# A change to a kernel

A Trainium2 kernel in Tile for eight cores. Each change is traced through the code before it is run; then its result is given, and at the end why.

## The inputs

From the reference program:

~~~python
kernel_name = 'mk_rec_standalone_d1_rec_r8_06926e'
_drawn_inputs = setup_float32
def setup_float32(seed: int=0):
    np.random.seed(seed)
    _w = jnp.asarray
    def _rec_inputs():
        import jax
        import jax.numpy as jnp
        _rk = jax.random.key(0)
        r_inputs = -0.000292821 + 1.00034 * jax.random.normal(jax.random.fold_in(_rk, 1), (1024, 32, 64), jnp.float32)
        return r_inputs
    r_inputs = _rec_inputs()
    def _L0_rec_setup():
        import jax, jax.numpy as jnp
        import numpy as np
        B, F_SIZE, DIM = (256, 32, 64)
        LAYER_SIZES = (128, 128)
        def _cin_forward(inputs, Ws, bs):
            batch, _, dim = inputs.shape
            x0 = inputs
            h = inputs
            finals = []
            n_layers = len(Ws)
            for i in range(n_layers):
                H = h.shape[1]
                M = x0.shape[1]
                z = jnp.einsum('bhd,bmd->bhmd', h, x0).reshape(batch, H * M, dim)
                out = jnp.einsum('bcd,oc->bod', z, Ws[i]) + bs[i][None, :, None]
                out = jax.nn.relu(out)
                size = Ws[i].shape[0]
                if i != n_layers - 1:
                    h = out[:, :size // 2, :]
                    finals.append(out[:, size // 2:, :])
                else:
                    finals.append(out)
            result = jnp.concatenate(finals, axis=1)
            return jnp.sum(result, axis=-1)
        key = jax.random.key(0)
        k1, k2, k3 = jax.random.split(key, 3)
        inputs = jax.random.normal(k1, (B, F_SIZE, DIM), dtype=jnp.float32)
        W0 = jax.random.normal(k2, (128, F_SIZE * F_SIZE), dtype=jnp.float32) * 0.03
        b0 = jnp.zeros((128,), dtype=jnp.float32)
        W1 = jax.random.normal(k3, (128, 64 * F_SIZE), dtype=jnp.float32) * 0.03
        b1 = jnp.zeros((128,), dtype=jnp.float32)
        return {'inputs': inputs, 'W0': W0, 'b0': b0, 'W1': W1, 'b1': b1}
    _L0_rec_all = _L0_rec_setup()
    _L0_rec_in = {k: v for k, v in _L0_rec_all.items() if k in ('W0', 'b0', 'W1', 'b1')}
    del _L0_rec_all
    return {'r_inputs': r_inputs, 'L0_rec_W0': _L0_rec_in['W0'], 'L0_rec_b0': _L0_rec_in['b0'], 'L0_rec_W1': _L0_rec_in['W1'], 'L0_rec_b1': _L0_rec_in['b1']}
def setup_float32(seed=0):
    import zlib
    import numpy as np
    out = dict(_drawn_inputs(seed))
    spreads = {'L0_rec_b0': (0.0, 0.1), 'L0_rec_b1': (0.0, 0.1)}
    factors = {}
    for name, (base, spread) in spreads.items():
        noise = np.random.default_rng([zlib.crc32(name.encode()), seed]).standard_normal(out[name].shape)
        drawn = base * np.exp(spread * noise) if base else spread * noise
        out[name] = jnp.asarray(drawn.astype(out[name].dtype))
    for name, factor in factors.items():
        out[name] = (out[name] * factor).astype(out[name].dtype)
    return out
def setup_inputs():
    return {k: jnp.asarray(v).astype(jnp.bfloat16) for k, v in setup_float32(0).items()}
~~~

## The kernel

This version passes the check below.

~~~python
from concourse import mybir
import concourse.bass as bass
BF = mybir.dt.bfloat16
F32 = mybir.dt.float32
AF = mybir.ActivationFunctionType
ALU = mybir.AluOpType
SG = 2048
NSG = 4
GROUPS = [(0, 512), (512, 512), (1024, 1024)] + [(1024 * k, 1024) for k in range(2, 7)] + [(7168, 512), (7680, 512)]
EARLY = 6144 // 64
def input_shard_spec():
    return {"r_inputs": (("core_a", "core_b", "hbm"), None, None)}
def kernel(tc, ins, outs):
    nc = tc.nc
    x, W0, b0, W1, b1 = (ins[k] for k in ("r_inputs", "L0_rec_W0", "L0_rec_b0", "L0_rec_W1", "L0_rec_b1"))
    out = outs[0]
    PS = bass.MemoryType.PSUM
    xd = nc.dram_tensor("xd", [48, 128, 64], BF)
    with (
        tc.tile_pool(name="const", bufs=1) as const,
        tc.tile_pool(name="xp", bufs=3) as xp,
        tc.tile_pool(name="ap", bufs=3) as apool,
        tc.tile_pool(name="zp", bufs=4) as zp,
        tc.tile_pool(name="ps", bufs=1, space=PS) as ps,
    ):
        def view(base, off, dims):
            return bass.AP(base.tensor, base.offset + off, [list(base.ap[0])] + [list(d) for d in dims])
        flat = xd[:, :, :].rearrange("m b d -> m (b d)")
        def src(row, dims, n, col):
            return bass.AP(flat.tensor, flat.offset + row * 8192 + col, [[8192 * s, c] for s, c in dims] + [[1, n]])
        xt = {}
        U = const.tile([128, 8192], BF, name="U")
        def alloc_x(k):
            xt[k] = dict(S=xp.tile([128, 4, SG], BF, name="S"), D=xp.tile([128, 512], BF, name="D"),
                         E=xp.tile([128, 512], BF, name="E"))
        def stage_main(eng, lo, hi):
            eng.dma_start(out=xd[0:32, lo:hi, :], in_=x[lo:hi, :, :].rearrange("b m d -> m b d"))
        def stage_dup(eng, lo, hi):
            eng.dma_start(out=xd[32:48, lo:hi, :], in_=x[lo:hi, 0:16, :].rearrange("b m d -> m b d"))
        def load_u(eng, lo, hi):
            for c in range(4):
                eng.dma_start(out=U[32 * c:32 * c + 32, lo:hi], in_=src(0, [(1, 4), (4, 8)], hi - lo, lo))
        def load_s(eng, lo, hi):
            k = lo // SG
            for t in range(4):
                eng.dma_start(out=xt[k]["S"][:, t, lo - SG * k:hi - SG * k], in_=src(t, [(1, 16), (4, 8)], hi - lo, lo))
        def load_de(eng, k, r0, r1):
            for name, row in (("D", 0), ("E", 16)):
                a = bass.AP(flat.tensor, flat.offset + row * 8192 + SG * k + 512 * r0, [[512, r1 - r0], [8192, 32], [1, 512]])
                eng.dma_start(out=xt[k][name][32 * r0:32 * r1, :], in_=a)
        wh = const.tile([128, 48, 32], BF, name="wh")
        w1s = const.tile([128, 64, 32], BF, name="w1s")
        bias16 = const.tile([128, 2], BF, name="bias16")
        bias = const.tile([128, 2], F32, name="bias")
        ones = const.tile([128, 128], BF, name="ones")
        ident = const.tile([128, 128], BF, name="ident")
        def prologue():
            alloc_x(0)
            stage_main(nc.sync, 0, 8)
            stage_dup(nc.scalar, 0, 8)
            nc.scalar.dma_start(out=wh[:, 0:32, :], in_=W0[:, :].rearrange("o (h m) -> o h m", m=32))
            nc.vector.memset(ones[:], 1.0)
            nc.gpsimd.affine_select(out=ident[:], in_=ones[:], pattern=[[-1, 128]], base=0, channel_multiplier=1,
                                    compare_op=ALU.is_equal, fill=0.0)
            nc.gpsimd.dma_start(out=bias16[:, 0:1], in_=b0[:].unsqueeze(1))
            stage_main(nc.gpsimd, 8, 32)
            stage_dup(nc.gpsimd, 8, 32)
            nc.gpsimd.dma_start(out=w1s[:], in_=W1[:, :].rearrange("o (h m) -> o h m", m=32))
            nc.gpsimd.dma_start(out=bias16[:, 1:2], in_=b1[:].unsqueeze(1))
            stage_main(nc.gpsimd, 32, 64)
            stage_dup(nc.gpsimd, 32, 64)
            load_u(nc.scalar, 0, 512)
            load_s(nc.sync, 0, 512)
            load_de(nc.sync, 0, 0, 1)
        l0 = const.tile([128, 5, 128], BF, name="l0")
        l1 = const.tile([128, 16, 128], BF, name="l1")
        def weights0():
            wm = const.tile([128, 32, 48], BF, name="wm")
            nc.vector.tensor_copy(wm[:, :, 0:32], wh[:, 0:32, :])
            nc.vector.tensor_copy(wm[:, :, 32:48], wh[:, 0:32, 0:16])
            nc.vector.tensor_copy(wh[:, 32:48, :], wh[:, 0:16, :])
            sp = const.tile([128, 4, 4, 32], BF, name="sp")
            whf = wh[:].rearrange("o h m -> o (h m)")
            wmf = wm[:].rearrange("o h m -> o (h m)")
            for t in range(4):
                nc.vector.tensor_tensor(sp[:, t].rearrange("o c (r a) -> o c r a", a=8), view(wmf, t, [[4, 4], [49, 4], [196, 8]]),
                                        view(whf, 32 * t, [[128, 4], [33, 4], [132, 8]]), op=ALU.add)
            nc.vector.tensor_scalar_mul(sp[:, 0, 0, :], sp[:, 0, 0, :], 0.5)
            spl = const.tile([128, 4, 32], BF, name="spl")
            nc.vector.tensor_copy(spl[:], view(wmf, 16, [[0, 4], [49, 32]]))
            wps = ps.tile([128, 512], F32, name="wps", tag="o10")
            for t in range(4):
                nc.tensor.matmul(wps[:, 128 * t:128 * t + 128], sp[:, t].rearrange("o c r -> o (c r)"), ident[:], start=True, stop=True)
            nc.scalar.copy(l0[:, 0:4, :], wps[:].rearrange("p (j o) -> p j o", o=128))
            wps2 = ps.tile([128, 128], F32, name="wps2", tag="o11")
            nc.tensor.matmul(wps2[:], spl[:].rearrange("o r s -> o (r s)"), ident[:], start=True, stop=True)
            nc.scalar.copy(l0[:, 4, :], wps2[:])
        def weights1():
            w1d = const.tile([128, 64, 48], BF, name="w1d")
            nc.vector.tensor_copy(bias[:, 1:2], bias16[:, 1:2])
            nc.vector.tensor_copy(w1d[:, :, 0:32], w1s[:])
            nc.vector.tensor_copy(w1d[:, :, 32:48], w1s[:, :, 0:16])
            w1f = w1d[:].rearrange("o h m -> o (h m)")
            w1p = const.tile([128, 4, 4, 16, 8], BF, name="w1p")
            for i in range(4):
                nc.gpsimd.tensor_copy(w1p[:, i], view(w1f, 48 * i, [[1, 4], [193, 16], [4, 8]]))
                wq = ps.tile([128, 512], F32, name="wq", tag="o1%d" % (i % 2 + 2))
                for t in range(4):
                    nc.tensor.matmul(wq[:, 128 * t:128 * t + 128], w1p[:, i, t].rearrange("o h m -> o (h m)"), ident[:], start=True, stop=True)
                nc.scalar.copy(l1[:, 4 * i:4 * i + 4, :], wq[:].rearrange("p (j o) -> p j o", o=128))
        s0 = const.tile([128, 128], F32, name="s0")
        s1 = const.tile([128, 128], F32, name="s1")
        def bcast(t, k):
            return t.unsqueeze(1).to_broadcast([128, k, t.shape[1]])
        acc0 = {}
        Aof = {}
        def left(k, r0=0, r1=4):
            if r0 == 0:
                acc0[k] = [ps.tile([128, 512], F32, name="o0%d" % r, tag="o0%d" % r) for r in range(4)]
            zl = zp.tile([128, 512], BF, name="zl", tag="zl", bufs=2)
            nc.vector.tensor_mul(zl[0:32 * r1, :], xt[k]["D"][0:32 * r1, :], xt[k]["E"][0:32 * r1, :])
            for r in range(r0, r1):
                nc.tensor.matmul(acc0[k][r][:], l0[32 * r:32 * r + 32, 4, :], zl[32 * r:32 * r + 32, :], start=True, stop=False)
        def layer0(g):
            c0, n = GROUPS[g]
            k, off = c0 // SG, c0 % SG
            S = xt[k]["S"]
            o = acc0[k][off // 512:(off + n) // 512]
            z = zp.tile([128, 4, n], BF, name="z0", tag="z")
            for t in range(0, 4, 1024 // n):
                e = t + 1024 // n
                if e - t == 1:
                    nc.vector.tensor_mul(z[:, t, :], U[:, c0:c0 + n], S[:, t, off:off + n])
                else:
                    nc.vector.tensor_mul(z[:, t:e, :], bcast(U[:, c0:c0 + n], e - t), S[:, t:e, off:off + n])
            for t in range(4):
                for c in range(n // 512):
                    nc.tensor.matmul(o[c][:], l0[:, t, :], z[:, t, 512 * c:512 * c + 512], start=False, stop=(t == 3))
            hr = apool.tile([128, n], BF, name="hr", tag="hr")
            if g == 0:
                nc.vector.tensor_copy(bias[:, 0:1], bias16[:, 0:1])
                nc.vector.tensor_scalar(hr[0:64, :], o[0][0:64, :], bias[0:64, 0:1], 0.0, op0=ALU.add, op1=ALU.max)
                ho = apool.tile([128, n], BF, name="junk", tag="junk")
            else:
                ho = hr
            for j in range(n // 64):
                b = c0 // 64 + j
                nc.scalar.activation(ho[:, 64 * j:64 * j + 64], o[j // 8][:, 64 * (j % 8):64 * (j % 8) + 64], AF.Relu,
                                     bias=bias[:, 0:1], accum_out=s0[:, b:b + 1])
            A = []
            for i in range(4):
                a = apool.tile([128, n], BF, name="A%d" % i, tag="A%d" % i)
                nc.sync.dma_start(out=a[:], in_=hr[i:64:4, :].unsqueeze(1).to_broadcast([16, 8, n]))
                A.append(a)
            Aof[g] = A
        turn = [0]
        def layer1(g):
            c0, n = GROUPS[g]
            k, off = c0 // SG, c0 % SG
            S = xt[k]["S"]
            A = Aof.pop(g)
            nb = n // 512
            last = g == len(GROUPS) - 1
            o = []
            for c in range(nb):
                o.append(ps.tile([128, 512], F32, name="o1", tag="o1%d" % (turn[0] % 4)))
                turn[0] += 1
            junk = apool.tile([128, n], BF, name="junk", tag="junk")
            for i in range(4):
                z = zp.tile([128, 3, n], BF, name="z1", tag="z")
                zq = zp.tile([128, n], BF, name="zq", tag="zq", bufs=4)
                nc.gpsimd.tensor_mul(zq[:], A[i][:], S[:, 3, off:off + n])
                if g == 0:
                    for t in range(3):
                        nc.vector.tensor_mul(z[:, t, :], A[i][:], S[:, t, off:off + n])
                else:
                    nc.vector.tensor_mul(z[:], bcast(A[i][:], 3), S[:, 0:3, off:off + n])
                for t in range(4):
                    for c in range(nb):
                        rhs = (z[:, t, :] if t < 3 else zq[:])[:, 512 * c:512 * c + 512]
                        nc.tensor.matmul(o[c][:], l1[:, 4 * i + t, :], rhs, start=(i == 0 and t == 0), stop=(i == 3 and t == 3))
            nbat = n // 64
            na = nbat // 2 if last else nbat
            b = c0 // 64
            for j in range(na):
                nc.scalar.activation(junk[:, 64 * j:64 * j + 64], o[j // 8][:, 64 * (j % 8):64 * (j % 8) + 64], AF.Relu,
                                     bias=bias[:, 1:2], accum_out=s1[:, b + j:b + j + 1])
            if last:
                jf = const.tile([128, 4, 64], F32, name="jf")
                nc.vector.tensor_scalar(jf[:], o[0][:, 64 * na:512].rearrange("p (b d) -> p b d", d=64), bias[:, 1:2], 0.0,
                                        op0=ALU.add, op1=ALU.max)
                nc.vector.reduce_sum(s1[:, b + na:b + nbat], jf[:], axis=mybir.AxisListType.X)
        def ship(lo, hi):
            k = hi - lo
            s0b = const.tile([128, k], BF, name="s0b%d" % lo)
            s1b = const.tile([128, k], BF, name="s1b%d" % lo)
            fp = ps.tile([128, 192], F32, name="fp", tag="o00")
            mine = const.tile([k, 192], BF, name="mine%d" % lo)
            every = const.tile([k, 8, 192], BF, name="every%d" % lo)
            nc.vector.tensor_copy(s0b[64:128, :], s0[64:128, lo:hi])
            nc.tensor.matmul(fp[0:k, 0:64], s0b[64:128, :], ident[64:128, 64:128], start=True, stop=True)
            nc.vector.tensor_copy(s1b[:], s1[:, lo:hi])
            nc.tensor.matmul(fp[0:k, 64:192], s1b[:], ident[:], start=True, stop=True)
            nc.vector.tensor_copy(mine[:], fp[0:k, :])
            with tc.collective(replica_groups=[list(range(8))], shared_outs=[every[:]], sems=1) as cc:
                (recv,) = cc.sems
                cc.remote_dma_broadcast_einops(every[:], mine[:], remote_sem=recv, repeat="R p f -> S p R f")
                cc.wait_inc(recv, 16, acquire=[every[:]])
            nc.sync.dma_start(out=out.rearrange("(r p) f -> p r f", r=8)[lo:hi], in_=every[:])
        sched = tc.manual_schedule(engines={mybir.EngineType.PE, mybir.EngineType.DVE, mybir.EngineType.Activation,
                                            mybir.EngineType.Pool, mybir.EngineType.SP})
        with sched:
            prologue()
            weights0()
            left(0, 0, 1)
            load_u(nc.sync, 512, SG)
            load_s(nc.sync, 512, 1024)
            layer0(0)
            load_de(nc.sync, 0, 1, 4)
            left(0, 1, 4)
            layer0(1)
            load_s(nc.sync, 1024, SG)
            weights1()
            layer1(0)
            alloc_x(1)
            load_u(nc.sync, SG, 2 * SG)
            load_s(nc.sync, SG, 2 * SG)
            load_de(nc.sync, 1, 0, 4)
            stage_main(nc.gpsimd, 64, 128)
            stage_dup(nc.gpsimd, 64, 128)
            layer0(2)
            layer1(1)
            left(1)
            layer0(3)
            alloc_x(2)
            load_u(nc.sync, 2 * SG, 4 * SG)
            load_s(nc.sync, 2 * SG, 3 * SG)
            load_de(nc.sync, 2, 0, 4)
            layer0(4)
            layer1(2)
            left(2)
            layer0(5)
            layer1(3)
            layer0(6)
            alloc_x(3)
            load_s(nc.sync, 3 * SG, 4 * SG)
            load_de(nc.sync, 3, 0, 4)
            layer1(4)
            left(3)
            layer0(7)
            layer1(5)
            layer0(8)
            layer1(6)
            layer0(9)
            layer1(7)
            ship(0, EARLY)
            layer1(8)
            layer1(9)
            ship(EARLY, 128)
~~~

## The check

Each version is built for the chip and then run in the instruction-level simulator with its race detector on. The run must end, and the outputs must be finite and agree with the reference within bounds. A version can fail by a data race, a semaphore race, a deadlock, NaN or inf, wrong values, a read of memory that it has not written, or a refusal by the build. The simulator fills memory that was never written with NaN and refuses most reads of bytes that still belong to an earlier tile. Tile gives a tile its slot at its first write; tiles of one tag take their slots in the order in which the code first writes them, while other ready work may be reordered; a deadlock over slots is found when the kernel is built.

## Change 1, to the kernel above

~~~diff
--- before.py
+++ after.py
@@ -18,7 +18,7 @@
     xd = nc.dram_tensor("xd", [48, 128, 64], BF)
     with (
         tc.tile_pool(name="const", bufs=1) as const,
-        tc.tile_pool(name="xp", bufs=3) as xp,
+        tc.tile_pool(name="xp", bufs=2) as xp,
         tc.tile_pool(name="ap", bufs=3) as apool,
         tc.tile_pool(name="zp", bufs=4) as zp,
         tc.tile_pool(name="ps", bufs=1, space=PS) as ps,
@@ -28,11 +28,9 @@
         flat = xd[:, :, :].rearrange("m b d -> m (b d)")
         def src(row, dims, n, col):
             return bass.AP(flat.tensor, flat.offset + row * 8192 + col, [[8192 * s, c] for s, c in dims] + [[1, n]])
-        xt = {}
         U = const.tile([128, 8192], BF, name="U")
-        def alloc_x(k):
-            xt[k] = dict(S=xp.tile([128, 4, SG], BF, name="S"), D=xp.tile([128, 512], BF, name="D"),
-                         E=xp.tile([128, 512], BF, name="E"))
+        S = const.tile([128, 4, 8192], BF, name="S")
+        DE = {}
         def stage_main(eng, lo, hi):
             eng.dma_start(out=xd[0:32, lo:hi, :], in_=x[lo:hi, :, :].rearrange("b m d -> m b d"))
         def stage_dup(eng, lo, hi):
@@ -40,38 +38,71 @@
         def load_u(eng, lo, hi):
             for c in range(4):
                 eng.dma_start(out=U[32 * c:32 * c + 32, lo:hi], in_=src(0, [(1, 4), (4, 8)], hi - lo, lo))
-        def load_s(eng, lo, hi):
-            k = lo // SG
-            for t in range(4):
-                eng.dma_start(out=xt[k]["S"][:, t, lo - SG * k:hi - SG * k], in_=src(t, [(1, 16), (4, 8)], hi - lo, lo))
-        def load_de(eng, k, r0, r1):
+        def load_s(eng, lo, hi, ts=range(4)):
+            for t in ts:
+                eng.dma_start(out=S[:, t, lo:hi], in_=src(t, [(1, 16), (4, 8)], hi - lo, lo))
+        def load_de(eng, k):
+            DE[k] = []
             for name, row in (("D", 0), ("E", 16)):
-                a = bass.AP(flat.tensor, flat.offset + row * 8192 + SG * k + 512 * r0, [[512, r1 - r0], [8192, 32], [1, 512]])
-                eng.dma_start(out=xt[k][name][32 * r0:32 * r1, :], in_=a)
+                tl = xp.tile([128, 512], BF, name=name)
+                a = bass.AP(flat.tensor, flat.offset + row * 8192 + SG * k, [[512, 4], [8192, 32], [1, 512]])
+                eng.dma_start(out=tl[:], in_=a)
+                DE[k].append(tl)
         wh = const.tile([128, 48, 32], BF, name="wh")
         w1s = const.tile([128, 64, 32], BF, name="w1s")
         bias16 = const.tile([128, 2], BF, name="bias16")
         bias = const.tile([128, 2], F32, name="bias")
-        ones = const.tile([128, 128], BF, name="ones")
+        ones = const.tile([128, 512], BF, name="ones")
+        zero = const.tile([32, 152], BF, name="zero")
         ident = const.tile([128, 128], BF, name="ident")
+        selS = const.tile([32, 152], BF, name="selS")
+        selU = const.tile([32, 128], BF, name="selU")
+        X0 = const.tile([32, SG], BF, name="X0")
+        def load_x0(eng, lo, hi):
+            eng.dma_start(out=X0[:, 64 * lo:64 * hi].rearrange("m (b d) -> m b d", d=64),
+                          in_=x[lo:hi, :, :].rearrange("b m d -> m b d"))
         def prologue():
-            alloc_x(0)
-            stage_main(nc.sync, 0, 8)
-            stage_dup(nc.scalar, 0, 8)
+            load_x0(nc.sync, 0, 8)
             nc.scalar.dma_start(out=wh[:, 0:32, :], in_=W0[:, :].rearrange("o (h m) -> o h m", m=32))
+            stage_main(nc.sync, 0, 32)
+            stage_dup(nc.scalar, 0, 32)
+            load_x0(nc.sync, 8, 32)
+            nc.vector.memset(zero[:], 0.0)
             nc.vector.memset(ones[:], 1.0)
-            nc.gpsimd.affine_select(out=ident[:], in_=ones[:], pattern=[[-1, 128]], base=0, channel_multiplier=1,
+            jp = [[-1, 19], [-4, 8]]
+            nc.gpsimd.affine_select(out=selS[:], in_=zero[:], pattern=jp, base=0, channel_multiplier=1,
+                                    compare_op=ALU.not_equal, fill=1.0)
+            nc.gpsimd.affine_select(out=selS[:], in_=selS[:], pattern=jp, base=32, channel_multiplier=1,
+                                    compare_op=ALU.not_equal, fill=1.0)
+            nc.gpsimd.affine_select(out=selU[:], in_=zero[:, 0:128], pattern=[[0, 4], [-1, 4], [-4, 8]], base=0,
+                                    channel_multiplier=1, compare_op=ALU.not_equal, fill=1.0)
+            nc.gpsimd.affine_select(out=ident[:], in_=ones[:, 0:128], pattern=[[-1, 128]], base=0, channel_multiplier=1,
                                     compare_op=ALU.is_equal, fill=0.0)
+            nc.gpsimd.dma_start(out=w1s[:], in_=W1[:, :].rearrange("o (h m) -> o h m", m=32))
             nc.gpsimd.dma_start(out=bias16[:, 0:1], in_=b0[:].unsqueeze(1))
-            stage_main(nc.gpsimd, 8, 32)
-            stage_dup(nc.gpsimd, 8, 32)
-            nc.gpsimd.dma_start(out=w1s[:], in_=W1[:, :].rearrange("o (h m) -> o h m", m=32))
             nc.gpsimd.dma_start(out=bias16[:, 1:2], in_=b1[:].unsqueeze(1))
-            stage_main(nc.gpsimd, 32, 64)
-            stage_dup(nc.gpsimd, 32, 64)
-            load_u(nc.scalar, 0, 512)
-            load_s(nc.sync, 0, 512)
-            load_de(nc.sync, 0, 0, 1)
+            load_de(nc.gpsimd, 0)
+            load_s(nc.sync, 512, 1024)
+            load_s(nc.sync, 1024, SG)
+        sel = {}
+        def bank(name, tag):
+            return ps.tile([128, 512], F32, name=name, tag=tag)
+        def warm(n):
+            w = bank("warm", "o00")
+            for _ in range(n):
+                nc.tensor.matmul(w[:], ones[:, 0:128], ones[:], start=True, stop=True)
+        def select_u(c, tag):
+            sel["U", c] = bank("selu", tag)
+            nc.tensor.matmul(sel["U", c][:], selU[:], X0[:, 512 * c:512 * c + 512], start=True, stop=True)
+        def select_s():
+            for t in range(4):
+                sel["S", t] = bank("sels", "o1%d" % t)
+                nc.tensor.matmul(sel["S", t][:], selS[:, 8 * t:8 * t + 128], X0[:, 0:512], start=True, stop=True)
+        def keep_u(c):
+            nc.scalar.copy(U[:, 512 * c:512 * c + 512], sel["U", c][:])
+        def keep_s():
+            for t in range(4):
+                nc.scalar.copy(S[:, t, 0:512], sel["S", t][:])
         l0 = const.tile([128, 5, 128], BF, name="l0")
         l1 = const.tile([128, 16, 128], BF, name="l1")
         def weights0():
@@ -88,100 +119,105 @@
             nc.vector.tensor_scalar_mul(sp[:, 0, 0, :], sp[:, 0, 0, :], 0.5)
             spl = const.tile([128, 4, 32], BF, name="spl")
             nc.vector.tensor_copy(spl[:], view(wmf, 16, [[0, 4], [49, 32]]))
-            wps = ps.tile([128, 512], F32, name="wps", tag="o10")
+            wps = ps.tile([128, 512], F32, name="wps", tag="o01")
             for t in range(4):
                 nc.tensor.matmul(wps[:, 128 * t:128 * t + 128], sp[:, t].rearrange("o c r -> o (c r)"), ident[:], start=True, stop=True)
             nc.scalar.copy(l0[:, 0:4, :], wps[:].rearrange("p (j o) -> p j o", o=128))
-            wps2 = ps.tile([128, 128], F32, name="wps2", tag="o11")
+            wps2 = ps.tile([128, 128], F32, name="wps2", tag="o02")
             nc.tensor.matmul(wps2[:], spl[:].rearrange("o r s -> o (r s)"), ident[:], start=True, stop=True)
             nc.scalar.copy(l0[:, 4, :], wps2[:])
-        def weights1():
-            w1d = const.tile([128, 64, 48], BF, name="w1d")
-            nc.vector.tensor_copy(bias[:, 1:2], bias16[:, 1:2])
+        w1d = const.tile([128, 64, 48], BF, name="w1d")
+        w1p = const.tile([128, 4, 4, 16, 8], BF, name="w1p")
+        def dup1():
             nc.vector.tensor_copy(w1d[:, :, 0:32], w1s[:])
             nc.vector.tensor_copy(w1d[:, :, 32:48], w1s[:, :, 0:16])
-            w1f = w1d[:].rearrange("o h m -> o (h m)")
-            w1p = const.tile([128, 4, 4, 16, 8], BF, name="w1p")
-            for i in range(4):
-                nc.gpsimd.tensor_copy(w1p[:, i], view(w1f, 48 * i, [[1, 4], [193, 16], [4, 8]]))
-                wq = ps.tile([128, 512], F32, name="wq", tag="o1%d" % (i % 2 + 2))
-                for t in range(4):
-                    nc.tensor.matmul(wq[:, 128 * t:128 * t + 128], w1p[:, i, t].rearrange("o h m -> o (h m)"), ident[:], start=True, stop=True)
-                nc.scalar.copy(l1[:, 4 * i:4 * i + 4, :], wq[:].rearrange("p (j o) -> p j o", o=128))
+        def perm1(eng, i):
+            eng.tensor_copy(w1p[:, i], view(w1d[:].rearrange("o h m -> o (h m)"), 48 * i, [[1, 4], [193, 16], [4, 8]]))
+        def weights1(i):
+            wq = bank("wq", "o1%d" % i)
+            for t in range(4):
+                nc.tensor.matmul(wq[:, 128 * t:128 * t + 128], w1p[:, i, t].rearrange("o h m -> o (h m)"), ident[:], start=True, stop=True)
+            nc.scalar.copy(l1[:, 4 * i:4 * i + 4, :], wq[:].rearrange("p (j o) -> p j o", o=128))
         s0 = const.tile([128, 128], F32, name="s0")
         s1 = const.tile([128, 128], F32, name="s1")
         def bcast(t, k):
             return t.unsqueeze(1).to_broadcast([128, k, t.shape[1]])
         acc0 = {}
         Aof = {}
-        def left(k, r0=0, r1=4):
-            if r0 == 0:
-                acc0[k] = [ps.tile([128, 512], F32, name="o0%d" % r, tag="o0%d" % r) for r in range(4)]
+        def left(k):
             zl = zp.tile([128, 512], BF, name="zl", tag="zl", bufs=2)
-            nc.vector.tensor_mul(zl[0:32 * r1, :], xt[k]["D"][0:32 * r1, :], xt[k]["E"][0:32 * r1, :])
-            for r in range(r0, r1):
-                nc.tensor.matmul(acc0[k][r][:], l0[32 * r:32 * r + 32, 4, :], zl[32 * r:32 * r + 32, :], start=True, stop=False)
+            nc.vector.tensor_mul(zl[:], DE[k][0][:], DE[k][1][:])
+            acc0[k] = acc0.get(k, []) + [bank("o0%d" % r, "o0%d" % r) for r in range(len(acc0.get(k, [])), 4)]
+            for r in range(4):
+                first = k > 0 or r > 0
+                nc.tensor.matmul(acc0[k][r][:], l0[32 * r:32 * r + 32, 4, :], zl[32 * r:32 * r + 32, :], start=first, stop=not first)
+        hrs = {}
         def layer0(g):
             c0, n = GROUPS[g]
             k, off = c0 // SG, c0 % SG
-            S = xt[k]["S"]
+            if g == 0:
+                acc0[0] = [bank("o00", "o00")]
             o = acc0[k][off // 512:(off + n) // 512]
             z = zp.tile([128, 4, n], BF, name="z0", tag="z")
-            for t in range(0, 4, 1024 // n):
-                e = t + 1024 // n
-                if e - t == 1:
-                    nc.vector.tensor_mul(z[:, t, :], U[:, c0:c0 + n], S[:, t, off:off + n])
-                else:
-                    nc.vector.tensor_mul(z[:, t:e, :], bcast(U[:, c0:c0 + n], e - t), S[:, t:e, off:off + n])
+            for t in range(4):
+                if g == 0:
+                    nc.vector.tensor_mul(z[:, t, :], U[:, 0:512], sel["S", t][:])
+                elif n == 1024 or g == 1:
+                    nc.vector.tensor_mul(z[:, t, :], U[:, c0:c0 + n], S[:, t, c0:c0 + n])
+                elif t % 2 == 0:
+                    nc.vector.tensor_mul(z[:, t:t + 2, :], bcast(U[:, c0:c0 + n], 2), S[:, t:t + 2, c0:c0 + n])
             for t in range(4):
                 for c in range(n // 512):
-                    nc.tensor.matmul(o[c][:], l0[:, t, :], z[:, t, 512 * c:512 * c + 512], start=False, stop=(t == 3))
-            hr = apool.tile([128, n], BF, name="hr", tag="hr")
+                    nc.tensor.matmul(o[c][:], l0[:, t, :], z[:, t, 512 * c:512 * c + 512], start=(g == 0 and t == 0),
+                                     stop=(g > 0 and t == 3))
+        def evac0(g):
+            c0, n = GROUPS[g]
+            o = acc0[c0 // SG][c0 % SG // 512:(c0 % SG + n) // 512]
             if g == 0:
-                nc.vector.tensor_copy(bias[:, 0:1], bias16[:, 0:1])
-                nc.vector.tensor_scalar(hr[0:64, :], o[0][0:64, :], bias[0:64, 0:1], 0.0, op0=ALU.add, op1=ALU.max)
-                ho = apool.tile([128, n], BF, name="junk", tag="junk")
+                ho = apool.tile([128, n], BF, name="junk", tag="junk", bufs=2)
             else:
-                ho = hr
+                ho = hrs[g] = apool.tile([128, n], BF, name="hr", tag="hr")
             for j in range(n // 64):
                 b = c0 // 64 + j
                 nc.scalar.activation(ho[:, 64 * j:64 * j + 64], o[j // 8][:, 64 * (j % 8):64 * (j % 8) + 64], AF.Relu,
                                      bias=bias[:, 0:1], accum_out=s0[:, b:b + 1])
-            A = []
+        def hr_first():
+            hrs[0] = apool.tile([128, 512], BF, name="hr", tag="hr")
+            nc.vector.tensor_scalar(hrs[0][0:64, :], acc0[0][0][0:64, :], bias[0:64, 0:1], 0.0, op0=ALU.add, op1=ALU.max)
+        def spread(g):
+            n = GROUPS[g][1]
+            Aof[g] = []
             for i in range(4):
                 a = apool.tile([128, n], BF, name="A%d" % i, tag="A%d" % i)
-                nc.sync.dma_start(out=a[:], in_=hr[i:64:4, :].unsqueeze(1).to_broadcast([16, 8, n]))
-                A.append(a)
-            Aof[g] = A
+                nc.sync.dma_start(out=a[:], in_=hrs[g][i:64:4, :].unsqueeze(1).to_broadcast([16, 8, n]))
+                Aof[g].append(a)
         turn = [0]
+        o1 = {}
         def layer1(g):
             c0, n = GROUPS[g]
-            k, off = c0 // SG, c0 % SG
-            S = xt[k]["S"]
             A = Aof.pop(g)
             nb = n // 512
-            last = g == len(GROUPS) - 1
-            o = []
+            o = o1[g] = []
             for c in range(nb):
-                o.append(ps.tile([128, 512], F32, name="o1", tag="o1%d" % (turn[0] % 4)))
+                o.append(bank("o1", "o1%d" % (turn[0] % 4)))
                 turn[0] += 1
-            junk = apool.tile([128, n], BF, name="junk", tag="junk")
             for i in range(4):
                 z = zp.tile([128, 3, n], BF, name="z1", tag="z")
                 zq = zp.tile([128, n], BF, name="zq", tag="zq", bufs=4)
-                nc.gpsimd.tensor_mul(zq[:], A[i][:], S[:, 3, off:off + n])
-                if g == 0:
-                    for t in range(3):
-                        nc.vector.tensor_mul(z[:, t, :], A[i][:], S[:, t, off:off + n])
-                else:
-                    nc.vector.tensor_mul(z[:], bcast(A[i][:], 3), S[:, 0:3, off:off + n])
+                nc.gpsimd.tensor_mul(zq[:], A[i][:], S[:, 3, c0:c0 + n])
+                nc.vector.tensor_mul(z[:], bcast(A[i][:], 3), S[:, 0:3, c0:c0 + n])
                 for t in range(4):
                     for c in range(nb):
                         rhs = (z[:, t, :] if t < 3 else zq[:])[:, 512 * c:512 * c + 512]
                         nc.tensor.matmul(o[c][:], l1[:, 4 * i + t, :], rhs, start=(i == 0 and t == 0), stop=(i == 3 and t == 3))
+        def evac1(g):
+            c0, n = GROUPS[g]
+            o = o1.pop(g)
+            last = g == len(GROUPS) - 1
             nbat = n // 64
             na = nbat // 2 if last else nbat
             b = c0 // 64
+            junk = apool.tile([128, n], BF, name="junk", tag="junk", bufs=2)
             for j in range(na):
                 nc.scalar.activation(junk[:, 64 * j:64 * j + 64], o[j // 8][:, 64 * (j % 8):64 * (j % 8) + 64], AF.Relu,
                                      bias=bias[:, 1:2], accum_out=s1[:, b + j:b + j + 1])
@@ -194,7 +230,7 @@
             k = hi - lo
             s0b = const.tile([128, k], BF, name="s0b%d" % lo)
             s1b = const.tile([128, k], BF, name="s1b%d" % lo)
-            fp = ps.tile([128, 192], F32, name="fp", tag="o00")
+            fp = ps.tile([128, 192], F32, name="fp", tag="o03")
             mine = const.tile([k, 192], BF, name="mine%d" % lo)
             every = const.tile([k, 8, 192], BF, name="every%d" % lo)
             nc.vector.tensor_copy(s0b[64:128, :], s0[64:128, lo:hi])
@@ -211,49 +247,91 @@
                                             mybir.EngineType.Pool, mybir.EngineType.SP})
         with sched:
             prologue()
+            warm(5)
+            select_u(0, "o03")
+            select_s()
+            keep_u(0)
             weights0()
-            left(0, 0, 1)
-            load_u(nc.sync, 512, SG)
-            load_s(nc.sync, 512, 1024)
+            select_u(1, "o01")
+            keep_u(1)
+            nc.vector.tensor_copy(bias[:], bias16[:])
             layer0(0)
-            load_de(nc.sync, 0, 1, 4)
-            left(0, 1, 4)
+            left(0)
+            hr_first()
+            keep_s()
+            spread(0)
+            dup1()
+            select_u(2, "o10")
+            keep_u(2)
+            select_u(3, "o11")
+            keep_u(3)
+            perm1(nc.gpsimd, 0)
             layer0(1)
-            load_s(nc.sync, 1024, SG)
-            weights1()
+            perm1(nc.vector, 1)
+            perm1(nc.gpsimd, 2)
+            perm1(nc.vector, 3)
+            evac0(1)
+            for i in range(4):
+                weights1(i)
+            layer0(2)
+            evac0(0)
+            for lo, hi in ((32, 64), (64, 128)):
+                stage_main(nc.gpsimd, lo, hi)
+                stage_dup(nc.gpsimd, lo, hi)
             layer1(0)
-            alloc_x(1)
+            evac0(2)
+            load_s(nc.sync, SG, 2 * SG)
+            spread(1)
             load_u(nc.sync, SG, 2 * SG)
-            load_s(nc.sync, SG, 2 * SG)
-            load_de(nc.sync, 1, 0, 4)
-            stage_main(nc.gpsimd, 64, 128)
-            stage_dup(nc.gpsimd, 64, 128)
-            layer0(2)
+            load_de(nc.sync, 1)
             layer1(1)
+            evac1(0)
+            spread(2)
+            evac1(1)
             left(1)
             layer0(3)
-            alloc_x(2)
+            evac0(3)
+            load_s(nc.sync, 2 * SG, 3 * SG)
             load_u(nc.sync, 2 * SG, 4 * SG)
-            load_s(nc.sync, 2 * SG, 3 * SG)
-            load_de(nc.sync, 2, 0, 4)
+            load_de(nc.sync, 2)
+            spread(3)
             layer0(4)
+            evac0(4)
             layer1(2)
+            spread(4)
+            evac1(2)
+            load_s(nc.sync, 3 * SG, 4 * SG)
             left(2)
             layer0(5)
+            evac0(5)
+            spread(5)
             layer1(3)
+            evac1(3)
             layer0(6)
-            alloc_x(3)
-            load_s(nc.sync, 3 * SG, 4 * SG)
-            load_de(nc.sync, 3, 0, 4)
+            evac0(6)
+            spread(6)
+            load_de(nc.sync, 3)
             layer1(4)
+            evac1(4)
             left(3)
             layer0(7)
+            evac0(7)
+            spread(7)
             layer1(5)
+            evac1(5)
             layer0(8)
+            layer0(9)
+            evac0(8)
+            evac0(9)
+            spread(8)
+            spread(9)
             layer1(6)
-            layer0(9)
+            evac1(6)
             layer1(7)
+            evac1(7)
             ship(0, EARLY)
             layer1(8)
+            evac1(8)
             layer1(9)
+            evac1(9)
             ship(EARLY, 128)
~~~

### Trace

1. Diff in order.
   - xp goes from 3 to 2 bufs. `S` becomes one const tile [128,4,8192], and D/E become per-k tiles inside `load_de`.
   - `ones` widens to 512 columns. New const tiles are zero, selS, selU and X0.
   - The prologue loads X0 from x, stages batches 0..32, builds the selectors by `affine_select`, and issues `load_de(nc.gpsimd, 0)` and two `load_s`.
   - New PE selections write tags o00 (warm), o03/o01/o10/o11 (U) and o10..o13 (S), with ACT copies `keep_u` and `keep_s`.
   - wps and wps2 move to o01 and o02. weights1 is split into dup1, perm1 (DVE or Pool) and four PE/ACT steps on o10..o13.
   - `left` runs after `layer0(0)`, so the start/stop flags swap on bank o00.
   - layer0 splits into layer0, evac0 and spread; layer1 into layer1 and evac1. junk gets bufs=2 and fp moves to o03.
   - The schedule is rewritten, and ends with `spread(8)`, `spread(9)` ahead of `layer1(6)`.

2. SBUF bytes per partition.
   - Const: U 16384, S 65536, wh 3072, w1s 4096, X0 4096, ones 1024, zero/selS/selU/ident about 1120, l0 1280, l1 4096, wm 3072, sp 1024, spl 256, w1d 6144, w1p 4096, s0+s1 1024, jf 1024, ship tiles 512+768+6144. Total about 124.8 KB.
   - xp 4096; ap 6144+24576+4096 = 34816; zp 4·8192+2048+8192 = 43008.
   - Sum about 206,700 bytes. The Trainium skill's SBUF page gives about 208 KiB usable, which is 212,992. More than 6,000 bytes remain, and rounding small tiles up to 32 bytes costs far less than that.

3. Do the selectors reproduce the DMA layout?
   - selS column 8a+r holds value m−a−4r. `not_equal` keeps zero and fills 1 where m=a+4r; the second pass uses base 32 and fills 1 where m=a+4r−32, keeping earlier ones. The maximum a+4r is 18+28=46, giving row 14.
   - Slice `8*t:8*t+128` covers a from t to t+15, so partition 8a'+r takes row (t+a'+4r) mod 32. `src(t, [(1,16),(4,8)])` reads row t+a'+4r of xd, whose rows 32..47 repeat 0..15. The layouts match.
   - selU column 32c+8a+r selects a+4r, the same as `load_u`. Pattern counts 19·8=152 and 4·4·8=128 equal the tile widths.
   - One 1.0 per column over bf16 data gives exact fp32, so the bf16 copies are exact.

4. Is X0 whole before use? Batches 0..8 fill columns 0..512 and 8..32 fill 512..2048. `select_u(3)` reads 1536..2048, the last written columns. U 0..2048 comes from four `keep_u`, and 2048..8192 from two `load_u`. S 0..512 comes from `keep_s`, 512..2048 from the two prologue loads, then three SG blocks. Every range is written ahead of its reader in code order, and Tile places the waits.

5. Does xd hold the rows read? `load_de(0)` and the early `load_s` read batches 0..32, staged above them. Batches 32..128 are staged on Pool after `evac0(0)` in the code, before `load_s(SG, 2*SG)`.

6. Operand legality. `tensor_mul(z, U, sel["S", t])` has one PSUM input, which VectorE permits. Pool touches only SBUF. perm1's furthest element is 144+3+2895+28=3070, under 3072. Selection matmuls are K=32, M=128, N=512, one bank each.

7. Accumulation flags on o00. layer0(0) issues `start=(g == 0 and t == 0)` and no stop. left(0) gives r=0 `start=False, stop=True`. Nothing else writes o00 between them, and the skill's PSUM page says a start clears only its own bank. For r=1..3, left starts and layer0(1) or layer0(2) stops. hr_first and evac0(0) come after left(0). For k≥1, left starts all four banks as before.

8. PSUM turnover.
   - o00: warm, acc. o01: wps, selu1, acc. o02: wps2, acc. o03: selu0, acc, fp.
   - o10: sels0, selu2, wq0, o1. o11: sels1, selu3, wq1, o1. o12 and o13: sels, wq, o1.
   - ACT order is keep_u0, l0 copies, keep_u1, keep_s, keep_u2, keep_u3, evac0(1), the l1 copies. Each copy frees a bank for a PE write later in PE order, and no ACT step needs a PE step behind one waiting on it. keep_s needs select_s, which stands before layer0(0) on PE.
   - DVE and ACT both read the sels banks, as they do o00; Tile orders same-bank accesses of two engines.
   - Could row tiles collide, since select_u(1) uses row tile 0 and left r=1 uses rows 32..63 on o01? keep_u(1) must release the bank between them.

9. D/E with two bufs: load_de(2) follows left(1) and load_de(3) follows left(2), so two generations suffice. The z ring of 4 is filled by DVE and drained by PE in the same order. hr has 3 slots; the fourth, evac0(3), needs spread(0), long issued.

10. A tags with 3 slots.
   - spread(3): after layer1(1), live 2,3. spread(4): live 2,3,4. spread(5): after layer1(2), live 3,4,5. spread(7): after layer1(4), live 5,6,7. spread(8): after layer1(5), live 6,7,8.
   - spread(9) would be a fourth, so it needs group 6's slot, released only by layer1(6), written later. Is that a cycle?
   - SP stops at spread(9). layer1(6) runs on Pool, DVE and PE and reads A[6], issued earlier on SP, S already loaded, and its o1 banks freed by earlier evac1 steps. Nothing in layer1(6) needs an SP instruction after spread(9); the next SP work is the output store in ship.
   - The z slots for layer0(8) and layer0(9) come before layer1(6) on both DVE and PE. With per-engine order, SP resumes after layer1(6). No cycle in the engine queues.

11. Evacuation coverage. The `t % 2 == 0` branch serves groups 8 and 9 with t=0..1 and 2..3. evac1(9) keeps na=4 and jf for the rest. ship(0, 96) follows evac1(7), and batches 0..95 end with group 6. fp in o03 follows evac0(9).

12. Early bias: `tensor_copy(bias[:], bias16[:])` waits for both Pool DMAs, which wait on nothing from DVE.

13. Weighing. The riskiest new access is `spread(9)`, whose slot frees later in the code; it closes because layer1(6) uses no later SP instruction. A smaller doubt is whether the builder accepts a two-dim pattern over a flat tile, though the counts agree. The forecast is a pass.

Verdict before the run: it passes the check (chance of passing: 80 in 100).

### Result

The version passed the check.

## Why change 1 passed

A near version deadlocked:

~~~text
concourse.bass_interp.DeadlockException: Deadlock detected!
Tile wps2_198 (needed by I-199, InstMatmult from kernel.py::127) is waiting for a slot of tag 'o02' of pool 'ps' (bufs=1); all of that tag's slots are held by selu_177.
If the tiles on a line above must be live at the same time, raise bufs= for their tag or give some of them another tag.
Core 0, ins I-200, InstTensorCopy from kernel.py::128 deadlocked waiting for instruction I-199, InstMatmult from kernel.py::127 to complete in instruction I-200
Core 0, ins I-201, InstTensorCopy from kernel.py::102 deadlocked waiting for instruction I-200, InstTensorCopy from kernel.py::128 to start in instruction I-201
[cut]
~~~

From that version to this one:

~~~diff
--- before.py
+++ after.py
@@ -251,7 +251,7 @@
             select_u(0, "o03")
             select_s()
-            select_u(1, "o02")
             keep_u(0)
             weights0()
+            select_u(1, "o01")
             keep_u(1)
             nc.vector.tensor_copy(bias[:], bias16[:])
~~~

The riskiest place is the PSUM turnover in the new opening, where every tag of `ps` has one slot and PE and ACT each run in the written order. `weights0()` puts `wps` in `o01` and `wps2` in `o02`. This version writes `select_u(1, "o01")` after `weights0()`: its bank is freed by `nc.scalar.copy(l0[:, 0:4, :], wps[:]...)`, which precedes `keep_u(1)` on ACT, and `wps2` finds `o02` empty. `keep_u(1)` then frees `o01` before `left(0)` needs it.

The near version wrote `select_u(1, "o02")` before `keep_u(0)` and `weights0()`. The message says `wps2` waits for `o02`, held by `selu`. That `selu` is read only by `keep_u(1)`, which the order puts on ACT behind `nc.scalar.copy(l0[:, 4, :], wps2[:])`. That copy waits for the `wps2` matmul, and the matmul waits for the slot, so the cycle closes. The copy of I-200 waiting on matmul I-199 is printed; I-201 waits for I-200 to start, which fits ACT's queue order. The rule comes from the message (one slot per tag) together with the code's order under `tc.manual_schedule`.

On a chip. No chip run of this version is shown, and a pass in the simulator leaves that open.

The trace in hindsight. The forecast was right. Step 8 decided it: it lists `o01: wps, selu1, acc` and `o02: wps2, acc` and gives the ACT order with the l0 copies before keep_u1, an order that the near version shares; what differs there is that `selu1` took `o02` ahead of `wps2`. Step 8 asserts the general claim without walking this pair.

Step 10 is false in "spread(4): live 2,3,4": `spread(4)` is written after `layer1(2)`, so group 2 is already consumed and the live groups are 3,4. Step 12 is too strong in "which wait on nothing from DVE": on Pool the bias DMAs stand behind `affine_select` calls that read `zero` and `ones`, which DVE fills by memset. That is harmless, because those memsets precede the bias copy on DVE.

The pass settles the doubt about the two-dim `affine_select` pattern and the fourth A tile of `spread(9)`.

To carry over. When a manually scheduled change moves a PSUM tile to another one-slot tag, check that the copy freeing the old tile stands, on its engine, before any instruction that waits for the new tile.
